# Layer norm, cross-attention, routed mixture of experts, output gate and residual

A Trainium2 kernel in Tile, and a series of changes to it. Each change is traced through the code, then its result is given.

The kernel handles eight batches as four pairs in `for j in range(NP)`, calling `gate_layer`, then `half_layers` or `last_half_layers`, then `outputs` for each pair. The matrix products use a seven-product block scheme: TensorE multiplies blocks and block differences into eight PSUM banks, while VectorE and ScalarE add the results, apply activations and weigh hidden chunks by router probabilities. String tables such as `SLOTS_0`, `UNITS_0` and `LATE` give the order of the products and of the add, silu and weighing steps. `outputs` calls `run(point)` at named points, where the steps that prepare the next pair (transposed blocks, scores, softmax, router) are interleaved. Apart from the semaphores that `half_product` allocates, Tile supplies the semaphores for each tile's readers and writers, so program order decides which value a reader sees.

## The inputs

The reference program's inputs, by name, type and shape:

~~~text
x: float32 [8, 512, 256]
cond_1024: float32 [8, 256]
ctx_1024: float32 [8, 64, 256]
L0_xcond_ln_gamma: float32 [256]
L0_xcond_ln_beta: float32 [256]
L0_xcond_Wq: float32 [256, 256]
L0_xcond_Wk: float32 [256, 256]
L0_xcond_Wv: float32 [256, 256]
L0_xcond_router_W: float32 [768, 3]
L0_xcond_router_b: float32 [3]
L0_xcond_e_w1: float32 [3, 768, 512]
L0_xcond_e_b1: float32 [3, 512]
L0_xcond_e_w2: float32 [3, 512, 256]
L0_xcond_e_b2: float32 [3, 256]
L0_xcond_gate_w1: float32 [768, 256]
L0_xcond_gate_b1: float32 [256]
L0_xcond_gate_w2: float32 [256, 256]
L0_xcond_gate_b2: float32 [256]
L0_xcond_out_w: float32 [256, 256]
L0_xcond_out_b: float32 [256]
~~~

## The kernel

This version passes the check below. Parts that the changes do not touch are left out, as marked.

~~~python
from contextlib import ExitStack
import concourse.bass as bass
import concourse.tile as tile
from concourse import mybir
from concourse.masks import make_identity
from concourse._compat import with_exitstack
F32 = mybir.dt.float32
AF = mybir.ActivationFunctionType
ALU = mybir.AluOpType
AX = mybir.AxisListType
PSUM = bass.MemoryType.PSUM
@with_exitstack
def kernel_body(
    ctx: ExitStack,
    tc: tile.TileContext,
    x: bass.AP,
    cond: bass.AP,
    context: bass.AP,
    ln_gamma: bass.AP,
    ln_beta: bass.AP,
    Wq: bass.AP,
    Wk: bass.AP,
# ... lines 23 to 36 left out
):
    nc = tc.nc
    P = 128
    B, T, H = x.shape
    CT = context.shape[1]
    E, C3, RH = e_w1.shape
    KH = H // P
    NT = T // P
    RC = RH // P
    NE = E * RC
    NCH = NE + H // P
    G0 = E * RH
    R0 = G0 + H
    ED = E - 1
    NP = B // 2
    LN_EPS = 1e-5
    SCALE = float(H) ** -0.5
    const = ctx.enter_context(tc.tile_pool(name="const", bufs=1))
    dram = ctx.enter_context(tc.tile_pool(name="dram", bufs=2, space=bass.MemoryType.DRAM))
    setup = ctx.enter_context(tc.tile_pool(name="setup", bufs=2))
    xpool = ctx.enter_context(tc.tile_pool(name="xpool", bufs=2))
    npool = ctx.enter_context(tc.tile_pool(name="npool", bufs=2))
    work = ctx.enter_context(tc.tile_pool(name="work", bufs=2))
    hpool = ctx.enter_context(tc.tile_pool(name="hpool", bufs=1))
    psum = ctx.enter_context(tc.tile_pool(name="psum", bufs=1, space=PSUM))
    spare = []
    bank_of = {}
    def bank(i, name):
        ps = psum.tile([P, 512], F32, tag=f"b{i}", name=name)
        bank_of[ps.name] = i
        return ps
    def spares(*banks):
        spare[:] = banks
    def misc(name):
        spare.append(spare.pop(0))
        return bank(spare[-1], name)
    spares(4, 6, 7, 5)
    def h_tile(i, name):
        return hpool.tile([P, E, RC, T], F32, tag=f"h{i}", name=name)
    ident = const.tile([P, P], F32, tag="ident", name="ident")
    eps_t = const.tile([P, 1], F32, tag="eps_t", name="eps_t")
    warm_t = const.tile([P, 1], F32, tag="warm_t", name="warm_t")
    behind_t = const.tile([P, 1], F32, tag="behind_t", name="behind_t")
    def gpsimd_behind(column):
        nc.gpsimd.tensor_copy(behind_t, column)
    def load_table(func):
        nc.scalar.activation(warm_t, warm_t, func)
    x_sb = {}
    TB = 32
    NH = T // 2
    NJ = NH // TB
    SIDES = [(i, h) for i in range(2) for h in range(2)]
    def side(i, h):
        q = (2 * i + h) * TB
        return slice(q, q + TB)
    def tile_rows(rows, a, h):
        lo = h * NH + a * P
        return rows[lo : lo + P, :].rearrange("(j r) d -> r j d", r=TB)
    def load_x(b):
        x_sb[b] = xpool.tile([P, NT, H], F32, tag="x", name=f"x_{b}")
# ... lines 97 to 102 left out
    def load_x_blocks(b):
        S["xb", b] = xpool.tile([P, KH, T], F32, tag="xb", name=f"xb_{b}")
        load_blocks([S["xb", b][:, k, :] for k in range(KH)], x[b], 5 if b == B - 2 else 0)
    def rows_of(w):
        return w.rearrange("(k p) n -> p k n", p=P)
    NX = B * CT // P
    HK = KH * RH
    scr_tiles = [h_tile(i, f"scr_{i}") for i in range(2)]
    def scratch(i, g):
        return scr_tiles[i][:, g].rearrange("p r t -> p (r t)")
    def by_k(flat, n):
        return flat.rearrange("p (k n) -> p k n", n=n)
# ... lines 115 to 126 left out
    NL = 2 * P + H
# ... lines 128 to 139 left out
    NR = NE + 5 * KH + E * KH
# ... lines 141 to 162 left out
    rb_c = const.tile([ED, 2], F32, tag="rb_c", name="rb_c")
# ... lines 164 to 166 left out
    rwd = const.tile([P, 3 * KH, ED], F32, tag="rwd", name="rwd")
    w1 = const.tile([P, 2 * KH, R0 + ED], F32, tag="w1", name="w1")
    ws = const.tile([P, 3, R0 // (2 * P), P], F32, tag="ws", name="ws")
# ... lines 170 to 178 left out
    def load_anchor(g):
        src = e_w1[g] if g < E else gate_w1
        nc.sync.dma_start(wa[g], rows_of(src[anchor, :]))
    def combine(a, sums, add):
        (a11, a12), (a21, a22) = a
        s1, s2, s4 = sums
# ... lines 185 to 203 left out
    cols = const.tile([P, NR], F32, tag="cols", name="cols")
# ... lines 205 to 210 left out
    QB = 32
    condT = const.tile([P, KH, QB], F32, tag="condT", name="condT")
    nc.gpsimd.memset(condT, 0.0)
    vT = const.tile([P, KH, B * CT], F32, tag="vT", name="vT")
    mr = const.tile([P, KH, B, CT], F32, tag="mr", name="mr")
# ... lines 216 to 224 left out
    gg = const.tile([P, H], F32, tag="gg", name="gg")
    in_order.close()
    ps_wake = []
    def wake(n):
        if not ps_wake:
            ps_wake.append(misc("ps_wake"))
        for _ in range(n):
            nc.tensor.matmul(ps_wake[0][:, :P], zeros, zeros, start=True, stop=True)
# ... lines 233 to 240 left out
    HALVES = [slice(d * NX // 2 * P, (d + 1) * NX // 2 * P) for d in range(2)]
# ... lines 242 to 295 left out
    rbias = const.tile([P, NP, ED], F32, tag="rbias", name="rbias")
    def row_half(i):
        return slice(i * CT, (i + 1) * CT)
    rbd = dram.tile([2, NP, ED], F32, tag="rbd", name="rbd")
# ... lines 300 to 313 left out
    def store_router_anchor():
        nc.gpsimd.dma_start(rbd.rearrange("i j e -> e (i j)"), rrow)
# ... lines 316 to 321 left out
    def router_column():
        nc.gpsimd.tensor_tensor(gg, rw_all[:, :, ED], rw_all[:, :, 0], ALU.subtract)
        nc.gpsimd.tensor_tensor(gg, gg, gamma_all, ALU.mult)
# ... lines 325 to 330 left out
    def store_router_rows(j):
        S["vrd", j] = dram.tile([2, ED, CT], F32, tag="vrd", name=f"vrd_{j}")
# ... lines 333 to 336 left out
    def spread_router_rows(j):
        vrd = S.pop(("vrd", j))
        S["vr", j] = work.tile([P, ED, 2, TB], F32, tag="vr", name=f"vr_{j}", bufs=1)
# ... lines 340 to 344 left out
    abias = const.tile([P, NCH, B], F32, tag="abias", name="abias")
    ar = {}
    def turned(ps, rows_of_k, weights, first):
        for k in range(KH):
            w = weights[:, k, :].rearrange("p (c i f) -> p i c f", i=P // QB, f=QB)
# ... lines 350 to 355 left out
    def anchor_rows(g):
        ps = bank(3, "ps_ar_e")[:, : KH * QB]
        turned(ps, condT, wa[g], 0)
        ar[g] = setup.tile([P, KH * QB], F32, tag="ar", name="ar_e", bufs=1)
        nc.vector.transpose(ar[g], ps)
    def late_anchors():
# ... lines 362 to 365 left out
        blocks = work.tile([P, KH, T], F32, tag="xg", name="ar_blocks", bufs=1)[:, 0, :]
# ... lines 367 to 380 left out
    w2o = const.tile([P, NE, H], F32, tag="w2o", name="w2o")
    w2s = const.tile([P, 3, NE // 2, P], F32, tag="w2s", name="w2s")
    HC = P // 2
    wsub = const.tile([P, 2, 3, E, HC], F32, tag="wsub", name="wsub")
    b2o = const.tile([P, KH, E], F32, tag="b2o", name="b2o")
    b2T = const.tile([P, KH, QB], F32, tag="b2T", name="b2T")
    nc.gpsimd.memset(b2T, 0.0)
    ow_sb = const.tile([P, KH, H], F32, tag="ow_sb", name="ow_sb")
    gw2_sb = const.tile([P, KH, H], F32, tag="gw2_sb", name="gw2_sb")
    gw2s = const.tile([P, 3, P], F32, tag="gw2s", name="gw2s")
# ... lines 391 to 401 left out
    def late_scratch():
        scr = scratch(1, 1)
        wa[1], wa[2] = by_k(scr[:, :HK], RH), by_k(scr[:, HK:], RH)
    def load_second(e):
        if e + 1 < E:
            block = xpool.tile([P, KH, RH], F32, tag="xb", name=f"w2_{e}")
# ... lines 408 to 412 left out
    def transpose_second(u):
        e, i = u // 2, 2 * (u % 2)
        if u == 0:
            w2["T"] = [
                work.tile([P, T], F32, tag="r22", name="w2T_0", bufs=1),
                work.tile([P, 2, NJ, TB], F32, tag="w", name="w2T_1", bufs=1).rearrange(
# ... lines 419 to 442 left out
    SPLIT = (2, 4)
# ... lines 444 to 453 left out
    def restore_sub(p):
        (a11, _), (a21, _) = sub_weights(p)
        nc.gpsimd.tensor_scalar_mul(a11, a11, -1.0)
        nc.gpsimd.tensor_tensor(a21, a21, a11, ALU.add)
    def sub_weights(p):
        lo = P if p == 4 else 0
        w = w2o[:, 1::2, lo : lo + P].rearrange("p (e v) c -> p v e c", v=2)
        return [[w[:, v, :, i * HC : (i + 1) * HC] for v in range(2)] for i in sub_rows(p)]
    def sub_rows(p):
        return (1, 0) if p == 4 else (0, 1)
    def sub_sums(p):
        return [wsub[:, SPLIT.index(p), s] for s in (S1, S2, S4)]
    def sub_blocks(j, p):
        i, k = (1, 0) if p == 4 else (0, 1)
        return [
            [S["h", i][:, :, 2 * v + k, t * NH : (t + 1) * NH] for t in range(2)] for v in range(2)
        ]
    def sub_temps(j):
        def pieces(flat):
            return [by_e(flat[:, n * E * NH : (n + 1) * E * NH]) for n in range(2)]
        if j == JS:
            tail = pieces(S["vw", j])
        else:
            tail = [
                by_e(xpool.tile([P, NT, H], F32, tag="x", name=f"sub_{j}_{n}").rearrange("p t h -> p (t h)")[:, : E * NH])
                for n in range(2)
            ]
        held = work.tile([P, 2 * ED * T], F32, tag="pb", name=f"sub_{j}", bufs=1)
        S["sub", j] = {2: pieces(held), 4: tail}
    def by_e(flat):
        return flat.rearrange("p (e t) -> p e t", t=NH)
    def sub_step(j, p, n):
        (b11, b12), (b21, b22) = sub_blocks(j, p)
        t1, t2 = S["sub", j][p]
        dst, src = {0: (t1, b12), 1: (t1, b11), 5: (t2, b22), 2: (t2, t1), 3: (b12, b22), 4: (b21, t2)}[n]
        if n in (0, 5):
            nc.sync.dma_start(dst, src)
        else:
            nc.gpsimd.dma_start(dst, src, accum_op=ALU.add)
    def sub_operands(j, p, n):
        (a11, a12), (a21, a22) = sub_weights(p)
        s1, s2, s4 = sub_sums(p)
        (b11, b12), (b21, b22) = sub_blocks(j, p)
        t1, t2 = S["sub", j][p]
        return {
            1: (a11, b11), 2: (a12, b21), 3: (s4, b22), 4: (a22, b21),
            5: (s1, t1), 6: (s2, t2), 7: (a21, b12),
        }[n]
# ... lines 502 to 515 left out
    S = {}
    def statistics(b, t0, t1):
        j, i = b // 2, b % 2
        if b % 2 == 0 and t0 == 0:
            S["mv", j] = work.tile([P, 2, NT, nc.vector.BN_AGGR_DIM], F32, tag="mv", name=f"mv_{j}")
            S["sd", j] = work.tile([P, 2, NT], F32, tag="sd", name=f"sd_{j}")
        for t in range(t0, t1):
            st = work.tile([P, nc.vector.BN_STATS_DIM], F32, tag="st", name=f"st_{b}_{t}")
            nc.vector.bn_stats(st, x_sb[b][:, t, :])
            nc.vector.bn_aggr(S["mv", j][:, i, t, :], st)
    def deviation(j, i):
        nc.scalar.activation(S["sd", j][:, i, :], S["mv", j][:, i, :, 1], AF.Sqrt, bias=eps_t)
    def normalize(b, t0=0, t1=NT):
        mv, sd = (S[n, b // 2][:, b % 2] for n in ("mv", "sd"))
        if t0 == 0:
            S["rstd", b] = work.tile([P, NT], F32, tag="rstd", name=f"rstd_{b}")
            nc.vector.reciprocal(S["rstd", b], sd)
        rstd = S["rstd", b]
        xn = x_sb[b]
        for t in range(t0, t1):
            nc.vector.tensor_scalar(
                xn[:, t, :], x_sb[b][:, t, :], mv[:, t, 0:1], rstd[:, t : t + 1], ALU.subtract, ALU.mult
            )
        S["xn", b] = xn
    signed = const.tile([P, 2 * KH], F32, tag="signed", name="signed")
    def turn_signs():
        for a in (w1[:, 0, :R0], ws[:, S2], ws[:, S4], *(mr[:, k, 2 + k :: 2, :] for k in range(KH))):
            nc.scalar.mul(a, a, -1.0)
    def scale_x(dst, k, src, vector, turned=False):
        if turned:
            nc.scalar.activation(
                dst, src, AF.Identity, bias=signed[:, KH + k : KH + k + 1], scale=signed[:, k : k + 1]
            )
            return
        if vector:
            nc.vector.tensor_scalar(
                dst, src, gamma_c[:, k : k + 1], beta_c[:, k : k + 1], ALU.mult, ALU.add
            )
        else:
            nc.scalar.activation(
                dst, src, AF.Identity, bias=beta_c[:, k : k + 1], scale=gamma_c[:, k : k + 1]
            )
    def transpose_x(b):
        S["nxT", b] = npool.tile([P, KH, T], F32, tag="nxT", name=f"nxT_{b}")
# ... lines 560 to 566 left out
    def logits(j):
        if ("lg", j) not in S:
            S["lg", j] = work.tile([P, E, NJ], F32, tag="lg", name=f"lg_{j}")
            nc.gpsimd.memset(S["lg", j][:, 0, :], 0.0)
        return S["lg", j]
    def router_part(b, t0=0, t1=NT):
        j, a = b // 2, b % 2
        lg = logits(j)
        junk = work.tile([P, H], F32, tag="pv", name=f"junk_{b}", bufs=1)
        sums = lg[:, 2, a * NT : (a + 1) * NT]
        if j == 0:
            if t0 == 0:
                S["ls", b] = work.tile([P, NT], F32, tag="ls", name=f"ls_{b}")
# ... lines 580 to 590 left out
    def store_x(b):
        j, a = b // 2, b % 2
        if a == 0:
            S["xd", j] = dram.tile([2, T, H], F32, tag="xd", name=f"xd_{j}")
        for i, h in SIDES:
            nc.sync.dma_start(tile_rows(S["xd", j][i], a, h), S["xn", b][side(i, h), :, :])
    def regroup_x(b):
        xg = work.tile([P, KH, T], F32, tag="xg", name=f"xg_{b}", bufs=1)
        load_blocks([xg[:, k, :] for k in range(KH)], S["xd", b // 2][b % 2])
        S["xg", b] = xg
    def transpose_blocks(b):
        xg = S.pop(("xg", b))
        nxT = npool.tile([P, KH, T], F32, tag="nxT", name=f"nxT_{b}")
        S["nxT", b] = nxT
        for k in range(KH):
            nc.vector.transpose(nxT[:, k, :], xg[:, k, :])
            scale_x(nxT[:, k, :], k, nxT[:, k, :], False, b % 2 == k)
    def combine_x(j, engine, ts=range(4)):
        b11, b21, b12, b22 = (S["nxT", 2 * j + i][:, k, :] for i in range(2) for k in range(KH))
        if 0 in ts:
            S["T", j] = work.tile([P, 3, T], F32, tag="T", name=f"T_{j}", bufs=1)
        t1, t2, t4 = (S["T", j][:, i, :] for i in range(3))
        t3 = b12
        for i, (dst, p, q) in enumerate(((t1, b12, b11), (t2, b22, t1), (t3, b22, b12), (t4, b21, t2))):
            if i in ts:
                engine.tensor_tensor(dst, p, q, ALU.subtract)
    def add_x(j, ts):
        b11, b21, b12, b22 = (S["nxT", 2 * j + i][:, k, :] for i in range(2) for k in range(KH))
        if 0 in ts:
            S["T", j] = work.tile([P, 3, T], F32, tag="T", name=f"T_{j}", bufs=1)
        t1, t2, t4 = (S["T", j][:, i, :] for i in range(3))
        if 0 in ts:
            for dst, src in ((t1, b12), (t2, b22), (t4, b21)):
                nc.sync.dma_start(dst, src)
        for i, (dst, src) in enumerate(((t1, b11), (t2, t1), (b12, b22), (t4, t2))):
            if i in ts:
                nc.gpsimd.dma_start(dst, src, accum_op=ALU.add)
    def scores(j):
        ps = misc(f"ps_s_{j}")
        for g in range(2):
            for k in range(KH):
                for i, h in SIDES:
                    nc.tensor.matmul(
                        ps[side(i, h), g * NH : (g + 1) * NH],
                        mr[:, k, 2 * j + i, g * TB : (g + 1) * TB],
                        S["nxT", 2 * j + i][:, k, h * NH : (h + 1) * NH],
                        start=(k == 0),
                        stop=(k == KH - 1),
                    )
        S["ps_s", j] = ps
    def exponents(j):
        ps = S.pop(("ps_s", j))
        w = work.tile([P, 2, NJ, TB], F32, tag="w", name=f"w_{j}", bufs=1)
# ... lines 644 to 648 left out
        mx = work.tile([P, NJ], F32, tag="mx", name=f"mx_{j}")
        nc.vector.tensor_reduce(mx, tokens, AX.XY, ALU.max)
        sm = work.tile([P, NJ], F32, tag="sm", name=f"sm_{j}")
# ... lines 652 to 656 left out
        nmx = work.tile([P, NJ], F32, tag="nmx", name=f"nmx_{j}")
# ... lines 658 to 663 left out
    def sum_weights(j):
        nc.vector.tensor_reduce(
            S["sm", j], S["w", j].rearrange("p g j c -> p j g c"), AX.XY, ALU.add
        )
    def by_token(a):
        return a.unsqueeze(1).unsqueeze(3).to_broadcast([P, 2, NJ, TB])
    def softmax(j):
        w, sm = S["w", j], S.pop(("sm", j))
        rs = work.tile([P, NJ], F32, tag="rs", name=f"rs_{j}")
        nc.vector.reciprocal(rs, sm)
        nc.vector.tensor_tensor(w, w, by_token(rs), ALU.mult)
    def turn_weights(j):
        wT, w = work.tile([P, T], F32, tag="wT", name=f"wT_{j}", bufs=1), S["w", j]
# ... lines 677 to 683 left out
    def evidence_logits(j):
        w, vr = S["w", j], S["vr", j]
        S["le", j] = le = work.tile([P, ED, NJ], F32, tag="le", name=f"le_{j}")
        for e in range(ED):
            pv = work.tile([P, 2, NJ, TB], F32, tag="pv", name=f"pv_{j}_{e}", bufs=1)
# ... lines 689 to 694 left out
    def router_logits(j):
# ... lines 696 to 700 left out
        mx = work.tile([P, NJ], F32, tag="rmx", name=f"rmx_{j}")
# ... lines 702 to 705 left out
    def router_exp(j):
        S["ex", j] = work.tile([P, E, NJ], F32, tag="ex", name=f"ex_{j}")
        nc.scalar.activation(S["ex", j], S.pop(("lg", j)), AF.Exp)
    pr = const.tile([P, TB], F32, tag="pr", name="pr")
    nc.gpsimd.memset(pr, 0.0)
    def router(j):
        ex = S.pop(("ex", j))
        sm = work.tile([P, NJ], F32, tag="rsm", name=f"rsm_{j}")
        nc.vector.tensor_reduce(sm, ex.rearrange("p e j -> p j e"), AX.X, ALU.add)
        rs = work.tile([P, NJ], F32, tag="rrs", name=f"rrs_{j}")
# ... lines 716 to 720 left out
    def spread_probabilities(j):
        n = E * NJ
        prT = work.tile([P, TB], F32, tag="prT", name=f"prT_{j}", bufs=1)
        nc.vector.transpose(prT, pr)
        pd = dram.tile([len(SIDES), E * NH], F32, tag="pd", name=f"pd_{j}")
# ... lines 726 to 729 left out
        first = [work.tile([P, T], F32, tag=f"r1{i + 1}", name=f"pb0_{j}_{i}", bufs=1) for i in range(2)]
        rest = work.tile([P, 2, 2, ED, NH], F32, tag="pb", name=f"pb_{j}", bufs=1)
# ... lines 732 to 739 left out
    def probabilities(j, i, e):
        first, rest = S["pb", j]
        return rest[:, i, :, e - 1, :] if e else by_side(first[i])
    def by_side(flat):
        return flat.rearrange("p (h t) -> p h t", h=2)
    def value_weights(j, g, copy=nc.scalar.copy, whole=True):
        if ("vw", j) not in S and j > JS:
            S["vw", j] = w1[:, KH, :]
        elif ("vw", j) not in S:
            S["vw", j] = work.tile([P, R0 + ED], F32, tag="vw", name=f"vw_{j}", bufs=1)
# ... lines 750 to 761 left out
        if whole and g < E:
            value_differences(j, g)
    def value_differences(j, g):
        odd = (w1[:, KH, :] if j > JS else S["vw", j])[CT:, g * RH : (g + 1) * RH]
        odd = odd.rearrange("p (q i c) -> p q i c", i=2, c=P)
        nc.vector.tensor_tensor(odd[:, :, 0, :], odd[:, :, 0, :], odd[:, :, 1, :], ALU.subtract)
    JS = NP - 2
# ... lines 769 to 785 left out
    def block_columns(part):
        if part not in late_v:
            if part == 0:
                c0, n = 0, RH
                t4 = const.tile([P, RH], F32, tag="late_t4", name="late_t4")
# ... lines 791 to 799 left out
    def like(a, b):
        return a.rearrange("p (k n) -> p k n", k=KH) if len(b.shape) > 2 else a
    def late_difference(part, n):
        ((b11, b12), (b21, b22)), ts = block_columns(part)
        t1, t2, t4 = (t.rearrange("p k b c -> p k (b c)") if len(t.shape) > 3 else t for t in ts)
        dst, p, m = ((t1, b12, b11), (t2, b22, t1), (b12, b22, b12), (t4, b21, t2))[n]
        wide = next((a for a in (dst, p, m) if len(a.shape) > 2), dst)
        nc.vector.tensor_tensor(like(dst, wide) if len(dst.shape) == 2 else dst,
                                *(like(a, wide) if len(a.shape) == 2 else a for a in (p, m)), ALU.subtract)
    def late_product(part, n, ps, start=False):
        ((b11, b12), (b21, b22)), ts = block_columns(part)
        t1, t2, t4 = (t.rearrange("p k b c -> p k (b c)") if len(t.shape) > 3 else t for t in ts)
        rhs = {1: b11, 2: b21, 3: b22, 4: t4, 5: t1, 6: t2, 7: b12}[n]
        product(like(ps, rhs), block_rows(n), rhs, start)
    def late_homes(part):
        (c0, n) = (0, RH) if part == 0 else (2 * RH, RH // 2)
        first, second = S["vw", JS], w1[:, KH, :]
        return [a[:, c0 + i * n : c0 + (i + 1) * n] for a in (first, second) for i in range(2)]
    def late_values(part, banks):
        n = RH if part == 0 else RH // 2
        u, y, z = (bank(i, f"ps_late_{m}")[:, :n] for i, m in zip(banks, "uyz"))
        def plus(dst, ps):
            nc.vector.tensor_tensor(dst, dst, ps, ALU.add)
        def first():
            c11 = late_homes(part)[0]
            late_product(part, 1, u, True)
            nc.scalar.copy(c11, u)
            late_product(part, 2, y, True)
            plus(c11, y)
        def second():
            late_product(part, 6, u)
            nc.scalar.copy(late_homes(part)[1], u)
        def third():
            c22 = late_homes(part)[3]
            late_product(part, 7, u)
            nc.scalar.copy(c22, u)
            late_product(part, 5, z, True)
            return lambda: plus(c22, z)
        def fourth():
            late_product(part, 4, u)
            nc.scalar.copy(late_homes(part)[2], u)
            late_product(part, 3, z)
            plus(late_homes(part)[1], z)
            for g in (0, 1) if part == 0 else (2,):
                value_differences(JS, g)
        return first, second, third, fourth
    GROUPS = (NE // 2, *range(NE // 2))
    U, Z, Y = {}, {}, {}
    last_half, finished = {}, {}
    def product(ps, lhsT, rhs, start=False):
        return nc.tensor.matmul(ps, lhsT, rhs, start=start, stop=True, skip_group_check=not start)
    def half_product(ps, lhsT, rhs, half, start, ts):
# ... lines 852 to 854 left out
        else:
            tag = bank_of[ps.name]
            if tag not in finished:
                finished[tag] = [tc.alloc_semaphore(f"half_{tag}"), 0]
# ... lines 859 to 867 left out
    def read_bank(ps):
        last_half.pop(ps.name, None)
# ... lines 870 to 880 left out
    def add(n, i, d, part):
        h = chunk(n, i, d)
        nc.vector.tensor_tensor(h, h, part, ALU.add)
    def keep_part(n, i, d, part):
        nc.scalar.copy(chunk(n, i, d), part)
# ... lines 886 to 890 left out
    def hidden(j, q, k, i):
        return S["h", i, 2 * q // RC][:, (2 * q + k) % RC, :]
    def nx_factors(j, n, which):
        return nx_operands(j, n, which)[1:]
    def nx_operands(j, n, which):
# ... lines 896 to 898 left out
        def a(k, d):
            return w1[:, k, (c + d) * P : (c + d + 1) * P]
# ... lines 901 to 909 left out
        return dst.get(n), lhsT, rhs
    def nx_product(j, n, which, start=False):
        product(*nx_operands(j, n, which), start=start)
    def weigh_chunk(j, m, i, d):
# ... lines 914 to 928 left out
    def gate_layer(j, steps):
        n = 0
        def run(point):
            for step in steps.get(point, ()):
                step()
        for i in range(2):
            for k in range(KH):
                S["hg", i, k] = hpool.tile([P, T], F32, tag=f"hg{i}{k}", name=f"hg_{2 * j + i}_{k}")
        U[n], Z[n], Y[n] = (bank(i, f"ps_{u}_{j}_{n}") for i, u in ((0, "u"), (2, "z"), (3, "y")))
        nx_product(j, n, 1, True)
        keep_part(n, 0, 0, U[n])
        run(1)
        nx_product(j, n, 5, True)
        keep_part(n, 1, 1, Z[n])
        run(5)
        nx_product(j, n, 2, True)
        nx_product(j, n, 6)
        keep_part(n, 1, 0, U[n])
        run(6)
        nx_product(j, n, 3)
        run(3)
        nx_product(j, n, 7)
        run("sums")
        add(n, 1, 1, U[n])
        run(7)
    SLOTS = (
# ... lines 955 to 1008 left out
        "P4.4 P4.5 | w00.5 s00.6",
        "P3.6 P4.6 | df.5 s01.5 w00.6",
        "P3.4 P4.4 | s01.6 a10.6",
    )
    LATE = (
        "s01.4 a10.4",
        "s10.6 s10.4",
        "w10.6 w10.4 df.6 df.4",
        "w01.5 w01.6 w01.4",
    )
    HOME = {
        "U.0": 0, "Z.0": 2, "Y.0": 3, "W.0": 1, "Y.2": 4, "Z.2": 5, "U.1": 6, "Z.1": 7,
# ... lines 1021 to 1023 left out
    ORDER_3 = (
# ... lines 1025 to 1050 left out
        "P4.6t/0 P4.4b/1 df.6 P4.6t/1 P4.3b/0 U.6/0 w11.6 P4.3b/1 U.6/1 V.4/0 df.3 P4.5t/1 "
        "s01.3 V.4/1 P4.4t/0 w11.4 P4.6b/0 s01.5 P4.4t/1 P4.6b/1 w01.3 "
    )
    LATE_3 = (
        "",
        "s10.4 s01.4 s01.6",
        "w01.5 w10.4 w01.4 w01.6 df.4",
        "",
    )
    HOME_3 = {
        "Z.1": 7, "U.1": 4, "Z.3": 5, "I2.0": 6, "I3.0": 1, "U.2": 7, "W.0": 3, "Z.2": 6,
# ... lines 1062 to 1065 left out
    SLOTS_0 = (
# ... lines 1067 to 1105 left out
        "U.3 P2.4 | w10.2",
        "P3.4 P5.6 | w11.2 a00.4",
        "P7.6 Z.6 | a10.4 s00.4",
        "P7.4 P2.6 | w01.2 s10.4 w11.3",
        "P7.5 P7.6 | a00.6",
        "P2.5 P7.4 | w10.3 t0 s00.6",
        "Y.5 Z.5 | w00.4 a11.4",
        "P5.6 P5.5 | w10.4 s11.4",
        "P4.3 P7.5 | w00.6 k11.6 w11.4",
        "P5.5 P2.5 | a11.6 t1",
        "U.4 P4.3 | k11.5 a00.5 s11.6",
        "P4.4 P3.6 | a11.5 s01.3 w11.6",
        "U.6 V.6 | s00.5 w01.3",
        "P4.6 V.5 | s11.5 lg0.3 w00.5",
        "U.5 P3.5 | w11.5",
        "P4.5 P4.6 | lg1.0 lg1.1",
        "P3.5 P4.4 | s01.6 lg1.2 lg1.3",
        "P3.6 P4.5 | s01.4 a10.5",
    )
    UNITS_0 = (
        "s10.5 a10.6 s01.5",
        "t2 s10.6",
        "w10.5",
        "t3 xb0 xb1",
        "t4",
        "t5 w10.6",
    )
    LATE_0 = ("df.1 df.2 df.3 df.4 df.5 df.6", "", "", "w01.4 w01.5 w01.6")
    HOME_0 = {
        "U.0": 0, "Z.0": 2, "Y.0": 3, "W.0": 1, "U.2": 4, "Z.1": 5, "U.1": 6, "Y.1": 7, "Z.2": 1,
        "Y.2": 2, "U.6": 3, "U.3": 7, "Y.3": 0, "U.5": 2, "Z.3": 5, "U.4": 1, "Z.4": 0, "Y.4": 6,
        "Y.6": 4, "Z.6": 5, "Y.5": 6, "Z.5": 0,
    }
    def half_layers(j):
        slots, late, home = (SLOTS, LATE, HOME) if j else (SLOTS_0, LATE_0, HOME_0)
        W = {}
# ... lines 1142 to 1151 left out
        def nx_role(kind):
            return {"2": "Y", "3": "Z", "5": "Z"}.get(kind[1], "U")
# ... lines 1154 to 1252 left out
    TOP, BOTTOM = row_half(0), row_half(1)
    LOW, HIGH = slice(0, NH), slice(NH, T)
    def inner_tiles():
        first, second = (xpool.tile([P, NT, H], F32, tag="x", name=f"inner_{i}") for i in range(2))
# ... lines 1257 to 1295 left out
    def begin_inner():
        inner_tiles()
        inner_weights(((2, 0), (3, 0)))
    def inner_x(j, steps):
        x2, x3 = (S["nxT", 2 * j + i][:, 1, :] if ("nxT", 2 * j + i) in S else None for i in range(2))
        c1, c2, c3 = S["in"]
# ... lines 1302 to 1322 left out
        def a(v):
            q = 2 * m + v
            return w1[:, 1, 2 * q * P : (2 * q + 1) * P] if p == 2 else ws[:, S4, q, :]
# ... lines 1326 to 1335 left out
    def last_half_layers(j):
# ... lines 1337 to 1350 left out
        def bank_for(key):
            if key not in banks:
                banks[key] = bank(HOME_3[key], f"ps_{key[0].lower()}_{j}_{key[1:].replace('.', '_')}")
            return banks[key]
        def read(key):
            read_bank(banks[key])
            return banks[key]
        def run_half(key, half, lhsT, rhs, ts):
            start = key not in banks
            half_product(bank_for(key), lhsT, rhs, half, start, ts)
        EVIDENCE = {
# ... lines 1362 to 1392 left out
        def quarters(p, m):
            return S["h", p - 2, m].rearrange("p r (a t) -> p (r a) t", t=NH)
# ... lines 1395 to 1443 left out
    def gate_differences(j, steps=range(4)):
        (b11, b12), (b21, b22) = [[S["hg", i, k] for i in range(2)] for k in range(2)]
        if 0 in steps:
            gate_sums[j] = [
                work.tile([P, T], F32, tag=tag, name=f"g_{name}_{j}", bufs=n)
# ... lines 1449 to 1455 left out
    def outputs(j, steps):
        last = j == NP - 1
        if last:
            for p in SPLIT:
                restore_sub(p)
        def run(point):
            for step in steps.get(point, ()):
                step()
# ... lines 1464 to 1466 left out
        def scratch_x(tag):
            return work.tile([P, T], F32, tag=tag, name=f"g_{tag}_{j}", bufs=1)
        def gate(k, i, src, part=None):
            if part is not None:
                nc.vector.tensor_tensor(hg[k][i], src, part, ALU.add)
                src = hg[k][i]
            nc.scalar.activation(hg[k][i], src, AF.Sigmoid, bias=gb2_c[:, k : k + 1])
        t2, t3, t4 = gate_sums.pop(j)
        g1, g2, g22 = scratch_x("r11"), scratch_x("r12"), scratch_x("r22")
        u, z, y = (bank(i, f"ps_g{n}_{j}") for n, i in (("u", 0), ("z", 2), ("y", 4)))
        product(u, gw[0][0], b11, start=True)
        product(z, gw2s[:, S1, :], b12, start=True)
        finish, finish_silu, weigh_last, weigh_more = S.pop(("late", j))
        finish()
        nc.scalar.copy(g1, u)
        nc.scalar.copy(g22, z)
        run("first")
        spares(6, 7, 4)
        product(y, gw[0][1], b21, start=True)
        product(u, gw2s[:, S2, :], t2)
        nc.scalar.copy(g2, u)
# ... lines 1488 to 1499 left out
        NQ = NE // 2
        def a(q, i, k):
            return w2o[:, 2 * q + k, i * P : (i + 1) * P]
        def experts(ps, lhs, k, i, start=False):
            for q in range(NQ):
                product(ps, lhs(q), hidden(j, q, k, i), start=start and q == 0)
        def combo(s):
            return lambda q: w2s[:, s, q, :]
        def fourth_differences():
            def quarters(k, i, e, at):
                return S["h", i, e].rearrange("p c (h t) -> p (c h) t", h=2)[:, at, :]
            for e in range(E):
                for lo, step, op in ((1, 3, ALU.subtract), (0, 5, ALU.add)):
                    d, b21 = (
                        quarters(k, i, e, slice(lo + 2 * k, lo + 2 * k + step + 1, step))
                        for k, i in ((0, 1), (1, 0))
                    )
                    nc.vector.tensor_tensor(d, b21, d, op)
        def subtract(dst, other):
            (k, i), (k2, i2), (k3, i3) = dst, *other
            for e in range(E):
                d, p, m = (
                    S["h", ii, e].rearrange("p (q k) t -> p q k t", k=2)[:, :, kk, :]
                    for kk, ii in ((k, i), (k2, i2), (k3, i3))
                )
                nc.vector.tensor_tensor(d, p, m, ALU.subtract)
        def bias_sum(role, i, row):
            r = work.tile([P, T], F32, tag=role, name=f"{role}_{j}", bufs=1)
            nc.scalar.activation(
                by_side(r), probabilities(j, row, 1), AF.Identity, bias=b2o[:, i, 0:1],
                scale=b2o[:, i, 1:2],
            )
            for e in range(2, E):
                nc.vector.scalar_tensor_tensor(
                    by_side(r), probabilities(j, row, e), b2o[:, i, e : e + 1], by_side(r), ALU.mult, ALU.add
                )
            return r
        def keep(r, ps):
            nc.vector.tensor_tensor(r, r, ps, ALU.add)
        def store(yb, i, row, ts, queues):
            rows_out = out[2 * j + row, ts, :].rearrange("(j r) c -> r j c", r=TB)
            for m in range(P // TB):
                lo = i * P + m * TB
                queues[m % len(queues)].dma_start(
                    rows_out[:, :, lo : lo + TB],
                    yb[m * TB : (m + 1) * TB, ts].rearrange("r (j c) -> r j c", c=TB),
                )
        def finish(r, ps, i, row):
            nc.vector.tensor_tensor(r, r, ps, ALU.add)
            finish_sum(r, i, row)()
        def weigh_sum(r, i, row):
            nc.vector.tensor_tensor(r, r, S["hg", row, i], ALU.mult)
        def finish_sum(r, i, row):
            weigh_sum(r, i, row)
            return turn_sum(r, i, row)
        def turn_sum(r, i, row):
            yb = work.tile([P, T], F32, tag="yb", name=f"yb_{2 * j + row}_{i}")
            nc.vector.transpose(yb, r)
            def send():
                nc.gpsimd.dma_start(yb, S["xb", 2 * j + row][:, i, :], accum_op=ALU.add)
                store(yb, i, row, slice(0, T), (nc.sync,))
            return send
        def finish_early(r, i, row):
            xb = S["xb", 2 * j + row][:, i, :]
            yb = work.tile([P, T], F32, tag="yb", name=f"yb_{2 * j + row}_{i}")
            nc.vector.transpose(yb, xb)
            nc.vector.tensor_tensor(r, r, S["hg", row, i], ALU.mult)
            nc.vector.tensor_tensor(r, r, yb, ALU.add)
        def gated(ps, i, row, ts):
            g = S["hg", row, i][:, ts]
            nc.vector.tensor_tensor(g, ps, g, ALU.mult)
            return g
        def finish_late(r, ps, i, row):
            g = gated(ps, i, row, slice(0, T))
            nc.vector.tensor_tensor(r, r, g, ALU.add)
            nc.vector.transpose(g, r)
            store(g, i, row, slice(0, T), (nc.scalar, nc.sync))
        def split_products(sums, send):
            chain, banks = (
                {p: bank(b, f"ps_{name}{p}_{j}") for p, b in zip(SPLIT, bs)}
                for name, bs in (("chain", (0, 2)), ("split", (5, 4)))
            )
            tile_ = work.tile([P, KH, T], F32, tag="xg", name=f"sub_g_{j}", bufs=1)
            rest = {p: tile_[:, n, :] for n, p in enumerate(SPLIT)}
            near, far = ({p: (TOP, BOTTOM)[sub_rows(p)[n]] for p in SPLIT} for n in range(2))
            def home(p, n):
                if n in (1, 6, 7):
                    return chain[p][far[p], LOW]
                return banks[p][far[p] if n == 4 else near[p], HIGH if n in (3, 5) else LOW]
            def both(n):
                todo = [(home(p, n), *sub_operands(j, p, n)) for p in SPLIT]
                for e in range(E):
                    for ps, lhs, rhs in todo:
                        product(ps, lhs[:, e, :], rhs[:, e, :], start=n in (1, 2, 4, 5) and e == 0)
            def read(n, dst, rows, ts):
                for p in SPLIT:
                    src, to = home(p, n), dst[p][rows[p], ts]
                    if ts == slice(0, T):
                        src, to = src.unsqueeze(1).to_broadcast([HC, 2, NH]), by_side(to)
                    nc.scalar.copy(to, src)
            both(1)
            read(1, rest, near, LOW)
            both(2)
            for p in (4, 2):
                sub_step(j, p, 4)
            send()
            run("split")
            both(6)
            read(6, rest, near, HIGH)
            both(5)
            read(5, banks, far, HIGH)
            both(7)
            read(7, rest, far, slice(0, T))
            both(3)
            for p in SPLIT:
                nc.vector.tensor_tensor(sums[p], sums[p], rest[p], ALU.add)
            run("last")
            both(4)
            for i, p in enumerate(SPLIT):
                keep(sums[p], banks[p])
                weigh_sum(sums[p], i, 0)
        r11, r22, r12, r21 = (
            bias_sum(f"r{i + 1}{row + 1}", i, row) for i, row in ((0, 0), (1, 1), (0, 1), (1, 0))
        )
        ug = u
        u, y, z = (bank(i, f"ps_{n}2_{j}") for i, n in ((1, "u"), (3, "y"), (5, "z")))
        experts(u, lambda q: a(q, 0, 0), 0, 0, start=True)
        product(ug, gw[1][1], t4)
        gate(1, 0, ug)
        keep(r11, u)
        run("P1")
        experts(z, combo(S1), 0, 1, start=True)
        subtract((0, 1), ((1, 1), (0, 1)))
        keep(r22, z)
        run("P8")
        weigh_more()
        if not last:
            run("x0")
            sub_temps(j)
            for n in (0, 5, 1, 2):
                sub_step(j, 2, n)
            run("x1")
        subtract((0, 0), ((0, 1), (0, 0)))
        run("P5")
        experts(u, combo(S2), 0, 1)
        keep(r12, u)
        if not last:
            fourth_differences()
            sub_step(j, 4, 5)
            if j == JS:
                run("P6")
                (b11, b12), _ = sub_blocks(j, 4)
                nc.vector.tensor_tensor(S["sub", j][4][0], b12, b11, ALU.add)
            else:
                for n in (0, 1):
                    sub_step(j, 4, n)
            run("x2")
            sub_step(j, 4, 2)
            for p in SPLIT:
                sub_step(j, p, 3)
        else:
            gpsimd_behind(r12[:, 0:1])
        if j != JS:
            run("P6")
        if not last:
            experts(z, combo(S4), 1, 1)
            finish(r12, z, 0, 1)
            run("P3")
            experts(u, lambda q: a(q, 1, 0), 0, 0)
            keep(r21, u)
            keep(r22, u)
            send = finish_sum(r22, 1, 1)
            run("P7")
            split_products({2: r11, 4: r21}, send)
            turn_sum(r11, 0, 0)()
            run("turn")
            turn_sum(r21, 1, 0)()
            run("P4")
            return
        def turn_rest(r):
            rest = work.tile([P, 2, NT, P], F32, tag="xg", name="rest", bufs=1)
            for n, part in enumerate((S["hg", 0, 0], r)):
                pt = misc(f"pt_rest_{n}")
                for t in range(NT):
                    ts = slice(t * P, (t + 1) * P)
                    nc.tensor.transpose(pt[:, ts], part[:, ts], ident)
                nc.scalar.copy(rest[:, n, :, :].rearrange("p t c -> p (t c)"), pt)
            return rest
        def token_experts(ps, t):
            for q in range(NQ):
                product(ps, hidden(j, q, 1, 0)[:, t * P : (t + 1) * P], a(q, 0, 1), start=q == 0)
        def finish_rows(y, rest, ps, t, queue):
            nc.vector.tensor_tensor(y, ps, rest[:, 0, t, :], ALU.mult)
            nc.vector.tensor_tensor(y, y, rest[:, 1, t, :], ALU.add)
            queue.dma_start(out[2 * j, t * P : (t + 1) * P, :P], y)
# ... lines 1695 to 1707 left out
        y = work.tile([P, NT, P], F32, tag="yb", name="y_rows")
        for t in range(NT):
            finish_rows(y[:, t, :], rest, tokens[t], t, nc.sync if t % 2 else nc.scalar)
    with tc.manual_schedule(engines=None):
# ... lines 1712 to 1773 left out
        def begin_softmax():
            exponents(0)
            combine_x(0, nc.vector, (2,))
# ... lines 1777 to 1796 left out
        for j in range(NP):
            within, between = {}, {}
            def put(where, n, step, *args):
                where.setdefault(n, []).append(lambda: step(*args))
# ... lines 1801 to 1804 left out
                def value_product(g):
                    value_weights(0, g, lambda *args: copies.append(args), False)
                def copy_values():
                    nc.scalar.copy(*copies.pop(0))
# ... lines 1809 to 1826 left out
            if j + 1 < NP:
# ... lines 1828 to 1831 left out
                else:
                    put(between, "first", inner_weights, ((3, 1), (2, 1), (2, 2), (2, 4)))
                    put(between, "second", inner_weights, ((3, 2), (2, 3)))
                    put(between, "third", inner_weights, ((3, 3), (3, 4)))
                    put(between, "P1", inner_x, j + 1, ("x1",))
                put(between, "begin", transpose_blocks, b0)
                put(between, "gate", regroup_x, b1)
                put(between, "values", value_weights, j + 1, E)
                put(between, "begin", store_router_rows, j + 1)
                put(between, "P1", spread_router_rows, j + 1)
                if j == 0:
                    put(between, "first", lambda: nc.scalar.mul(signed, cols[:, NCH : NCH + 2 * KH], -1.0))
                    put(between, "P1", turn_signs)
                put(between, "P8", transpose_blocks, b1)
                if j == JS:
                    put(between, "P8", inner_x, j + 1, ("x4",))
                    put(between, "P3", inner_x, j + 1, ("d1", "d2", "d3", "d4", "x2", "x3"))
                if j + 1 == JS:
                    put(between, "P6", lambda: late[1]())
                put(between, "P6", scores, j + 1)
                if j + 1 == JS:
                    put(between, "P6", lambda: late.append(late[2]()))
                if j + 1 < JS:
                    put(between, "P6", value_weights, j + 1, 2, nc.scalar.copy, False)
                    put(between, "P3", value_differences, j + 1, 2)
                put(between, "P6", exponents, j + 1)
                if j + 1 == JS:
                    put(between, "P6", lambda: late.pop()())
                    put(between, "P3", lambda: late[3]())
                    for n in range(4):
                        put(between, "P3", late_difference, 1, n)
                for n, ts in enumerate(((0,), (1,), (3,))):
                    put(between, f"x{n}", add_x, j + 1, ts)
                put(between, "P6", add_x, j + 1, (2,))
                if j + 1 == JS:
                    def late_start():
                        late[:] = late_values(0, (0, 2, 4))
                    put(between, "P1", late_start)
                    put(between, "P5", lambda: late[0]())
                put(between, "P7", softmax, j + 1)
                if j + 1 < JS:
                    put(between, "P7", value_weights, j + 1, 0)
                put(between, "P7", evidence_logits, j + 1)
                put(between, "P7", router_logits, j + 1)
                put(between, "turn", turn_weights, j + 1)
                put(between, "turn", router_exp, j + 1)
            gate_layer(j, within)
            (half_layers if j + 1 < NP else last_half_layers)(j)
            outputs(j, between)
_INS = ["x", "cond_1024", "ctx_1024"] + [
# ... lines 1882 to 1887 left out
_OUTS = [((8, 512, 256), "float32")]
def kernel(**inputs):
# ... lines 1890 to 1896 left out
    for name in _INS:
        a = _np.ascontiguousarray(inputs[name])
        arrays[f"in_{name}_dram"] = a
        args.append(nc.dram_tensor(f"in_{name}_dram", a.shape, _mybir.dt.from_np(a.dtype), kind="ExternalInput").ap())
    for i, (shape, dtype) in enumerate(_OUTS):
        dt = _mybir.dt.from_np(_np.dtype(dtype))
        args.append(nc.dram_tensor(f"out_{i}_dram", shape, dt, kind="ExternalOutput").ap())
# ... lines 1904 to 1909 left out
~~~

## The check

Each version is built for the chip and then run in the instruction-level simulator with its race detector on. The run must end, and the outputs must be finite and agree with the reference within bounds. A version can fail by a data race (a PSUM bank conflict among them), a semaphore race, a deadlock, NaN or inf, wrong values, a read of memory that it has not written, or a refusal by the build. The simulator fills memory that was never written with NaN and refuses most reads of bytes that still belong to an earlier tile. Tile gives a tile its slot at its first write; tiles of one tag take their slots in the order in which the code first writes them, while other ready work may be reordered; a deadlock over slots is found when the kernel is built.

## Change 1, to the kernel above

~~~diff
--- before.py
+++ after.py
@@ -537,16 +537,7 @@
                 xn[:, t, :], x_sb[b][:, t, :], mv[:, t, 0:1], rstd[:, t : t + 1], ALU.subtract, ALU.mult
             )
         S["xn", b] = xn
-    signed = const.tile([P, 2 * KH], F32, tag="signed", name="signed")
-    def turn_signs():
-        for a in (w1[:, 0, :R0], ws[:, S2], ws[:, S4], *(mr[:, k, 2 + k :: 2, :] for k in range(KH))):
-            nc.scalar.mul(a, a, -1.0)
-    def scale_x(dst, k, src, vector, turned=False):
-        if turned:
-            nc.scalar.activation(
-                dst, src, AF.Identity, bias=signed[:, KH + k : KH + k + 1], scale=signed[:, k : k + 1]
-            )
-            return
+    def scale_x(dst, k, src, vector):
         if vector:
             nc.vector.tensor_scalar(
                 dst, src, gamma_c[:, k : k + 1], beta_c[:, k : k + 1], ALU.mult, ALU.add
@@ -604,7 +595,7 @@
         S["nxT", b] = nxT
         for k in range(KH):
             nc.vector.transpose(nxT[:, k, :], xg[:, k, :])
-            scale_x(nxT[:, k, :], k, nxT[:, k, :], False, b % 2 == k)
+            scale_x(nxT[:, k, :], k, nxT[:, k, :], False)
     def combine_x(j, engine, ts=range(4)):
         b11, b21, b12, b22 = (S["nxT", 2 * j + i][:, k, :] for i in range(2) for k in range(KH))
         if 0 in ts:
@@ -614,17 +605,6 @@
         for i, (dst, p, q) in enumerate(((t1, b12, b11), (t2, b22, t1), (t3, b22, b12), (t4, b21, t2))):
             if i in ts:
                 engine.tensor_tensor(dst, p, q, ALU.subtract)
-    def add_x(j, ts):
-        b11, b21, b12, b22 = (S["nxT", 2 * j + i][:, k, :] for i in range(2) for k in range(KH))
-        if 0 in ts:
-            S["T", j] = work.tile([P, 3, T], F32, tag="T", name=f"T_{j}", bufs=1)
-        t1, t2, t4 = (S["T", j][:, i, :] for i in range(3))
-        if 0 in ts:
-            for dst, src in ((t1, b12), (t2, b22), (t4, b21)):
-                nc.sync.dma_start(dst, src)
-        for i, (dst, src) in enumerate(((t1, b11), (t2, t1), (b12, b22), (t4, t2))):
-            if i in ts:
-                nc.gpsimd.dma_start(dst, src, accum_op=ALU.add)
     def scores(j):
         ps = misc(f"ps_s_{j}")
         for g in range(2):
@@ -1575,9 +1555,9 @@
             nc.vector.transpose(g, r)
             store(g, i, row, slice(0, T), (nc.scalar, nc.sync))
         def split_products(sums, send):
-            chain, banks = (
+            chain, fifth, banks = (
                 {p: bank(b, f"ps_{name}{p}_{j}") for p, b in zip(SPLIT, bs)}
-                for name, bs in (("chain", (0, 2)), ("split", (5, 4)))
+                for name, bs in (("chain", (0, 2)), ("fifth", (6, 7)), ("split", (5, 4)))
             )
             tile_ = work.tile([P, KH, T], F32, tag="xg", name=f"sub_g_{j}", bufs=1)
             rest = {p: tile_[:, n, :] for n, p in enumerate(SPLIT)}
@@ -1615,9 +1595,8 @@
                 nc.vector.tensor_tensor(sums[p], sums[p], rest[p], ALU.add)
             run("last")
             both(4)
-            for i, p in enumerate(SPLIT):
+            for p in SPLIT:
                 keep(sums[p], banks[p])
-                weigh_sum(sums[p], i, 0)
         r11, r22, r12, r21 = (
             bias_sum(f"r{i + 1}{row + 1}", i, row) for i, row in ((0, 0), (1, 1), (0, 1), (1, 0))
         )
@@ -1630,37 +1609,32 @@
         run("P1")
         experts(z, combo(S1), 0, 1, start=True)
         subtract((0, 1), ((1, 1), (0, 1)))
-        keep(r22, z)
-        run("P8")
         weigh_more()
         if not last:
-            run("x0")
             sub_temps(j)
             for n in (0, 5, 1, 2):
                 sub_step(j, 2, n)
-            run("x1")
+        keep(r22, z)
+        run("P8")
         subtract((0, 0), ((0, 1), (0, 0)))
         run("P5")
         experts(u, combo(S2), 0, 1)
         keep(r12, u)
         if not last:
             fourth_differences()
-            sub_step(j, 4, 5)
             if j == JS:
-                run("P6")
                 (b11, b12), _ = sub_blocks(j, 4)
                 nc.vector.tensor_tensor(S["sub", j][4][0], b12, b11, ALU.add)
-            else:
-                for n in (0, 1):
-                    sub_step(j, 4, n)
-            run("x2")
+            for n in (5,) if j == JS else (0, 5, 1):
+                sub_step(j, 4, n)
+            run("t1")
             sub_step(j, 4, 2)
             for p in SPLIT:
                 sub_step(j, p, 3)
+            run("t2")
         else:
             gpsimd_behind(r12[:, 0:1])
-        if j != JS:
-            run("P6")
+        run("P6")
         if not last:
             experts(z, combo(S4), 1, 1)
             finish(r12, z, 0, 1)
@@ -1671,7 +1645,8 @@
             send = finish_sum(r22, 1, 1)
             run("P7")
             split_products({2: r11, 4: r21}, send)
-            turn_sum(r11, 0, 0)()
+            finish_sum(r11, 0, 0)()
+            weigh_sum(r21, 1, 0)
             run("turn")
             turn_sum(r21, 1, 0)()
             run("P4")
@@ -1839,9 +1814,6 @@
                 put(between, "values", value_weights, j + 1, E)
                 put(between, "begin", store_router_rows, j + 1)
                 put(between, "P1", spread_router_rows, j + 1)
-                if j == 0:
-                    put(between, "first", lambda: nc.scalar.mul(signed, cols[:, NCH : NCH + 2 * KH], -1.0))
-                    put(between, "P1", turn_signs)
                 put(between, "P8", transpose_blocks, b1)
                 if j == JS:
                     put(between, "P8", inner_x, j + 1, ("x4",))
@@ -1860,9 +1832,11 @@
                     put(between, "P3", lambda: late[3]())
                     for n in range(4):
                         put(between, "P3", late_difference, 1, n)
-                for n, ts in enumerate(((0,), (1,), (3,))):
-                    put(between, f"x{n}", add_x, j + 1, ts)
-                put(between, "P6", add_x, j + 1, (2,))
+                for point, ts in (
+                    (("t2", (0, 1)), ("split", (2, 3))) if j == JS
+                    else (("t1", (0,)), ("t2", (1,)), ("P3", (2,)), ("split", (3,)))
+                ):
+                    put(between, point, combine_x, j + 1, nc.gpsimd, ts)
                 if j + 1 == JS:
                     def late_start():
                         late[:] = late_values(0, (0, 2, 4))
~~~

The change drops the sign turning of `nxT` and of the weights, builds the next pair's differences with `combine_x` on GpSimd in place of `add_x`, allocates `fifth` tiles and moves several steps of `outputs`. Two things are to be checked: whether unturned `nxT` blocks and unnegated `w1`, `ws` and `mr` agree in sign at every reader, and whether `combine_x` overwrites `b12` only after `scores` has read it.

In the version it starts from, `b % 2 == k` turned `b11` and `b22` of pairs 1 to 3, and `turn_signs` negated `w1[:, 0, :R0]`, `ws[:, S2]`, `ws[:, S4]` and the same blocks of `mr`. It ran at "P1" of `outputs(0)`, so pair 0's first layer used plain blocks, plain weights and `combine_x`. The diff removes both sides and gives later pairs the same four subtractions. In `scores` both `mr` and `nxT` are now plain. The last pair's inner factors are `w1[:, 1, ...]`, never negated, and `ws[:, S4, q, :]`, now plain like the `b22` it meets. Signs agree at each reader.

`scores` is put at "P6". Only entry 2 of `combine_x` writes `b12`: at "P3" for j = 0 and 1, at "split" for j = 2. `outputs` runs "P8", "t1", "t2", "P6", "P3", then "split", so both blocks exist before entry 0, and the overwrite follows the score matmuls.

`fifth` is never written and takes no slot. `finish_sum(r11, 0, 0)` and `weigh_sum(r21, 1, 0)` weigh each sum once.

Verdict: it passes the check.

Result: the version passed the check.

## Change 2, on top of change 1

~~~diff
--- before.py
+++ after.py
@@ -993,8 +993,8 @@
     LATE = (
         "s01.4 a10.4",
         "s10.6 s10.4",
-        "w10.6 w10.4 df.6 df.4",
-        "w01.5 w01.6 w01.4",
+        "w01.5 w01.6 w01.4 df.6 df.4",
+        "w10.6 w10.4",
     )
     HOME = {
         "U.0": 0, "Z.0": 2, "Y.0": 3, "W.0": 1, "Y.2": 4, "Z.2": 5, "U.1": 6, "Z.1": 7,
@@ -1090,7 +1090,7 @@
         "P7.5 P7.6 | a00.6",
         "P2.5 P7.4 | w10.3 t0 s00.6",
         "Y.5 Z.5 | w00.4 a11.4",
-        "P5.6 P5.5 | w10.4 s11.4",
+        "P5.6 P5.5 | s11.4",
         "P4.3 P7.5 | w00.6 k11.6 w11.4",
         "P5.5 P2.5 | a11.6 t1",
         "U.4 P4.3 | k11.5 a00.5 s11.6",
@@ -1565,7 +1565,9 @@
             def home(p, n):
                 if n in (1, 6, 7):
                     return chain[p][far[p], LOW]
-                return banks[p][far[p] if n == 4 else near[p], HIGH if n in (3, 5) else LOW]
+                if n == 5:
+                    return fifth[p][near[p], LOW]
+                return banks[p][far[p] if n == 4 else near[p], HIGH if n == 3 else LOW]
             def both(n):
                 todo = [(home(p, n), *sub_operands(j, p, n)) for p in SPLIT]
                 for e in range(E):
@@ -1585,9 +1587,10 @@
             send()
             run("split")
             both(6)
-            read(6, rest, near, HIGH)
+            read(6, banks, near, HIGH)
             both(5)
             read(5, banks, far, HIGH)
+            read(5, rest, near, HIGH)
             both(7)
             read(7, rest, far, slice(0, T))
             both(3)
~~~

The change sends product 5 of `split_products` to `fifth`, copies the product 6 result into `banks`, and edits the weighing steps in `LATE` and `SLOTS_0`. Two things are to be checked: whether every `w10` chunk of each pair is weighed before `experts(z, combo(S1), 0, 1)` reads it, and whether `both(3)` adds to the values that `read(6, banks, near, HIGH)` leaves in PSUM.

In pair 0, `s10.4` stands in `"P7.4 P2.6 | w01.2 s10.4 w11.3"`. Every later slot is printed, and none holds `w10.4` now; neither do `UNITS_0` and `LATE_0`. For pairs 1 and 2, `"w10.6 w10.4"` is the fourth string of `LATE`, and `weigh_more()`, the fourth step unpacked, follows `experts(z, combo(S1), 0, 1, start=True)`. Those chunks are read unweighed: one fault.

`both(2)` starts in `banks[p][near[p], LOW]` with `start=True`. The Trainium skill's page "PSUM — Partial Sum Buffer" says this clears the written-bits of the whole bank on those quadrants; matmuls set them again in columns 0 to 255 only. `read(6, banks, near, HIGH)` is a ScalarE copy, which sets no bit.

`both(3)` has `start` false, finds clear bits at `e == 0` and overwrites the copied chain. `rest` holds only product 5 there, so products 1 and 6 vanish from the near HIGH quarter of `r11` and `r21`, batch 0 included. The unweighed chunks stop nothing on the way; this loss removes whole products, and the outputs are wrong.

Verdict: it gives wrong values.

Result: the version gave wrong values.

~~~text
output 0 (8, 512, 256): relative error 1.669e-01 (under 2e-2 is asked for); farthest at (0, 485, 241): 3.4237208366394043 for -0.028407394886016846
~~~

## Change 3, on top of change 1

This one passes the check and is taken as given; later changes start from it.

~~~diff
--- before.py
+++ after.py
@@ -1555,9 +1555,9 @@
             nc.vector.transpose(g, r)
             store(g, i, row, slice(0, T), (nc.scalar, nc.sync))
         def split_products(sums, send):
-            chain, fifth, banks = (
+            chain, banks = (
                 {p: bank(b, f"ps_{name}{p}_{j}") for p, b in zip(SPLIT, bs)}
-                for name, bs in (("chain", (0, 2)), ("fifth", (6, 7)), ("split", (5, 4)))
+                for name, bs in (("chain", (0, 2)), ("split", (5, 4)))
             )
             tile_ = work.tile([P, KH, T], F32, tag="xg", name=f"sub_g_{j}", bufs=1)
             rest = {p: tile_[:, n, :] for n, p in enumerate(SPLIT)}
~~~

## Change 4, on top of change 3

~~~diff
--- before.py
+++ after.py
@@ -1090,7 +1090,7 @@
         "P7.5 P7.6 | a00.6",
         "P2.5 P7.4 | w10.3 t0 s00.6",
         "Y.5 Z.5 | w00.4 a11.4",
-        "P5.6 P5.5 | w10.4 s11.4",
+        "P5.6 P5.5 | s11.4",
         "P4.3 P7.5 | w00.6 k11.6 w11.4",
         "P5.5 P2.5 | a11.6 t1",
         "U.4 P4.3 | k11.5 a00.5 s11.6",
@@ -1103,14 +1103,14 @@
         "P3.6 P4.5 | s01.4 a10.5",
     )
     UNITS_0 = (
-        "s10.5 a10.6 s01.5",
-        "t2 s10.6",
-        "w10.5",
-        "t3 xb0 xb1",
+        "s10.5 w01.6 a10.6 s01.5",
+        "t2 s10.6 w01.4",
+        "",
+        "t3 xb0 xb1 w01.5",
         "t4",
-        "t5 w10.6",
+        "t5",
     )
-    LATE_0 = ("df.1 df.2 df.3 df.4 df.5 df.6", "", "", "w01.4 w01.5 w01.6")
+    LATE_0 = ("df.1 df.2 df.3 df.4 df.5 df.6", "", "", "w10.4 w10.5 w10.6")
     HOME_0 = {
         "U.0": 0, "Z.0": 2, "Y.0": 3, "W.0": 1, "U.2": 4, "Z.1": 5, "U.1": 6, "Y.1": 7, "Z.2": 1,
         "Y.2": 2, "U.6": 3, "U.3": 7, "Y.3": 0, "U.5": 2, "Z.3": 5, "U.4": 1, "Z.4": 0, "Y.4": 6,
~~~

The change, for the first pair, moves the `w01` weighing steps from `LATE_0` into `UNITS_0` and the `w10.4`, `w10.5` and `w10.6` steps into the last entry of `LATE_0`. Two things are to be checked: whether each `w01` step follows the `s01` step of its chunk, and whether the `w10` chunks are weighed before the `df` steps and `experts(z, combo(S1), 0, 1)` use them.

`s01.6` and `s01.4` stand in the last two lines of `SLOTS_0`, and `s01.5` in the first string of `UNITS_0`. The units continue the slots: `a10.5` of the last slot is taken up by `s10.5` of the first unit. `w01.6` is in the first string, after its silu in the slots, `w01.4` in the second and `w01.5` in the fourth. Each `w01` step follows its `s01` step.

`w10.4 w10.5 w10.6` now form the fourth string of `LATE_0`. `finish, finish_silu, weigh_last, weigh_more = S.pop(("late", j))` unpacks four steps for the four strings. `finish()` comes early in `outputs` with `df.1` to `df.6`; `weigh_more()` stands after `experts(z, combo(S1), 0, 1, start=True)` and `subtract((0, 1), ((1, 1), (0, 1)))`.

So the differences and that product take three of six groups without their probabilities. `subtract` has already replaced block (0, 1) in place when `weigh_more()` scales it, so a difference is weighed instead of the chunk. `experts(u, combo(S2), 0, 1)` reads it, and `keep(r12, u)` carries the wrong sum into the first 128 columns of batch 1.

Verdict: it gives wrong values.

Result: the version gave wrong values.

~~~text
output 0 (8, 512, 256): relative error 8.965e-02 (under 2e-2 is asked for); farthest at (1, 77, 72): -2.5751430988311768 for -0.8251968622207642
~~~

## Change 5, on top of change 3

~~~diff
--- before.py
+++ after.py
@@ -993,8 +993,8 @@
     LATE = (
         "s01.4 a10.4",
         "s10.6 s10.4",
-        "w10.6 w10.4 df.6 df.4",
-        "w01.5 w01.6 w01.4",
+        "w01.5 w01.6 w01.4 df.6 df.4",
+        "w10.6 w10.4",
     )
     HOME = {
         "U.0": 0, "Z.0": 2, "Y.0": 3, "W.0": 1, "Y.2": 4, "Z.2": 5, "U.1": 6, "Z.1": 7,
@@ -1090,7 +1090,7 @@
         "P7.5 P7.6 | a00.6",
         "P2.5 P7.4 | w10.3 t0 s00.6",
         "Y.5 Z.5 | w00.4 a11.4",
-        "P5.6 P5.5 | w10.4 s11.4",
+        "P5.6 P5.5 | s11.4",
         "P4.3 P7.5 | w00.6 k11.6 w11.4",
         "P5.5 P2.5 | a11.6 t1",
         "U.4 P4.3 | k11.5 a00.5 s11.6",
@@ -1103,14 +1103,14 @@
         "P3.6 P4.5 | s01.4 a10.5",
     )
     UNITS_0 = (
-        "s10.5 a10.6 s01.5",
-        "t2 s10.6",
-        "w10.5",
-        "t3 xb0 xb1",
+        "s10.5 w01.6 a10.6 s01.5",
+        "t2 s10.6 w01.4",
+        "",
+        "t3 xb0 xb1 w01.5",
         "t4",
-        "t5 w10.6",
+        "t5",
     )
-    LATE_0 = ("df.1 df.2 df.3 df.4 df.5 df.6", "", "", "w01.4 w01.5 w01.6")
+    LATE_0 = ("df.1 df.2 df.3 df.4 df.5 df.6", "", "", "w10.4 w10.5 w10.6")
     HOME_0 = {
         "U.0": 0, "Z.0": 2, "Y.0": 3, "W.0": 1, "U.2": 4, "Z.1": 5, "U.1": 6, "Y.1": 7, "Z.2": 1,
         "Y.2": 2, "U.6": 3, "U.3": 7, "Y.3": 0, "U.5": 2, "Z.3": 5, "U.4": 1, "Z.4": 0, "Y.4": 6,
~~~

The change swaps the weighing order of `w01` and `w10` chunks in `LATE`, `SLOTS_0`, `UNITS_0` and `LATE_0`, so that the `w10` steps named come last. Two things are to be checked: whether those `w10` chunks are weighed before the `df` steps and `experts(z, combo(S1), 0, 1)` use them, and whether each `w01` step moved forward follows the `s01` step of its chunk.

`half_layers` takes `LATE` for j = 1 and 2. Its third string is now `"w01.5 w01.6 w01.4 df.6 df.4"` and its fourth `"w10.6 w10.4"`, run by `weigh_more`, the fourth name unpacked from `S.pop(("late", j))`. `weigh_more()` stands below `experts(z, combo(S1), 0, 1, start=True)` and `subtract((0, 1), ((1, 1), (0, 1)))`. So `df.6`, `df.4` and the product in `z` use two of six groups before a probability reaches them, and `subtract` replaces block (0, 1) before the late weighing.

`keep(r22, z)` adds that product to columns 128 to 255 of batches 3 and 5. In pair 0 the same fault covers three groups: `LATE_0` runs `df.4 df.5 df.6` in its first string and `w10.4 w10.5 w10.6` in its fourth. It comes earlier but stops nothing, so all three pairs reach the comparison.

For `w01`, `LATE` has `s01.5` and `s01.6` in the slots before it and `s01.4` in its first string, with the weighing in its third. `UNITS_0` places `w01.6`, `w01.4` and `w01.5` after their silus. That order holds, but `r22` is already wrong.

Verdict: it gives wrong values.

Result: the version gave wrong values.

~~~text
output 0 (8, 512, 256): relative error 1.422e-01 (under 2e-2 is asked for); farthest at (5, 494, 131): -3.6429622173309326 for -1.878391981124878
~~~
